# A change to a kernel

A Trainium2 kernel in raw Bass. Each change is traced through the code before it is run; then its result is given, and at the end why.

## The inputs

From the reference program:

~~~python
kernel_name = 'mk_xattn_ffn_d2_seqx_r8_36dc61'
~~~

The reference program's inputs, by name, type and shape:

~~~text
x: float32 [4, 256, 256]
ctx_512: float32 [4, 256, 64]
L0_xattn_Wq: float32 [64, 64]
L0_xattn_Wk: float32 [64, 64]
L0_xattn_gamma_raw: float32 []
L0_ffn_norm1_w: float32 [256]
L0_ffn_norm2_w: float32 [256]
L0_ffn_wq: float32 [256, 2048]
L0_ffn_wk: float32 [256, 512]
L0_ffn_wv: float32 [256, 512]
L0_ffn_wo: float32 [2048, 256]
L0_ffn_gate_w: float32 [256, 8]
L0_ffn_w1: float32 [8, 256, 512]
L0_ffn_w3: float32 [8, 256, 512]
L0_ffn_w2: float32 [8, 512, 256]
L1_ffn_ln1_w: float32 [256]
L1_ffn_wq: float32 [256, 2048]
L1_ffn_wk: float32 [256, 512]
L1_ffn_wv: float32 [256, 512]
L1_ffn_wo: float32 [2048, 256]
L1_ffn_ln2_w: float32 [256]
L1_ffn_gate_w: float32 [256, 8]
L1_ffn_w1: float32 [8, 256, 1024]
L1_ffn_w2: float32 [8, 1024, 256]
L1_ffn_w3: float32 [8, 256, 1024]
~~~

## The kernel

This version passes the check below. Parts that the changes do not touch are left out, as marked.

~~~python
from contextlib import ExitStack
import numpy as np
import concourse.bass as bass
from concourse import mybir
F32 = mybir.dt.float32
# ... lines 6 to 11 stand in the diff
P = 128
NB, S, D = 4, 256, 256
CD = 64
NT = NB * S // P
KB = D // P
TS = S // P
EPS = 1e-5
TOPK_SIM = int(S * 0.3)
ROUNDS = -(-TOPK_SIM // 8)
GH, GD = 4, 16
XKV, XG, XD = 8, 4, 8
XV = XD + 1
XR = 64
PARTS_K = (0, 1, 2, 0, 1, 0)
NE = 8
CF = 256
NSLOT = (2 * NB * S + NE * (P - 1)) // P
EW = KB * 2 * CF + CF // P * D
CHUNK_W = NE * EW
NEG = -1.0e30
QW, KW = 2048, 512
# ... lines 33 to 38 stand in the diff
        self.hd = QW // heads
        self.units = heads // 2
        self.kunits = kv // 2
        self.scale = float(1.0 / np.sqrt(self.hd))
        self.chunks = f // CF
        self.steps = self.chunks * NSLOT
LAYERS = [Layer(0, 16, 4, 512, True, ACT.Silu), Layer(1, 32, 8, 1024, False, ACT.Relu)]
# ... lines 46 to 48 left out
def constants():
# ... lines 50 to 54 left out
    half = P // 2
# ... lines 56 to 60 left out
    part = np.zeros(XR, np.int64)
    part[:len(PARTS_K) * XD] = np.repeat(PARTS_K, XD)
    c[:, C_M1] = np.tile(np.where(part >= 1, -1.0, 0.0), P // XR)
    c[:, C_M2] = np.tile(np.where(part == 2, -1.0, 0.0), P // XR)
    c[:, C_IOTA:C_IOTA + NE] = np.arange(NE)
    c[:, C_THR:C_THR + NT] = P * np.arange(NT)
# ... lines 67 to 72 stand in the diff
    qk = scratch("g_qk", [CD, 2 * S])
    sim = [[scratch(f"g_sim{i}_{u}", [P, S]) for u in range(TS)] for i in range(2)]
    sig = [[scratch(f"g_sig{i}_{u}", [P, S]) for u in range(TS)] for i in range(2)]
# ... lines 76 to 79 left out
    norm = scratch("g_norm", [P, TS, D])
# ... lines 81 to 99 left out
    with nc.Block() as block:
        @block.sync
        def _(sp):
            sp.dma_start(wqk[:], g["wqk_in"]).then_inc(loaded, 16)
            sp.dma_start(ctx_t[:], g["ctx_t_in"]).then_inc(loaded, 16)
# ... lines 105 to 117 stand in the diff
            nc.gpsimd.memset(g["zero"][:], 0.0).then_inc(zeroed, 1)
            pool.wait_ge(loaded, 48)
            pool.wait_ge(stats, 2 * NT + 1)
            nc.gpsimd.tensor_tensor(qd[:, 1, :], qd[:, 0, :], con[:, C_HALF:C_HALF + NT], ALU.pow).then_inc(rstd, 1)
        @block.tensor
        def _(pe):
# ... lines 124 to 135 left out
            for b in range(NB):
# ... lines 137 to 140 left out
                for u in range(TS):
                    for v in range(TS):
                        mm = nc.tensor.transpose(bank[3][:, v * S + u * P:v * S + (u + 1) * P],
                                                 left[u][:, v * P:(v + 1) * P], ident)
                mm.then_inc(a_t, 1)
        @block.scalar
        def _(act):
            scale = float(1.0 / (np.sqrt(GD) * GH))
            for b in range(NB):
                act.wait_ge(q_mm, b + 1)
                act.wait_ge(s_mm, b * TS)
                for i in range(2):
                    nc.scalar.activation(qk[:, i * S:(i + 1) * S], bank[0][i * CD:(i + 1) * CD, 0:S],
                                         ACT.Copy).then_inc(q_sb, 1)
                for u in range(TS):
                    act.wait_ge(s_mm, b * TS + u + 1)
                    if b >= 2:
                        act.wait_ge(pick, (b - 1) * QK)
                    nc.scalar.activation(sim[b % 2][u][:], psS[b % 2][u][:, 0:S], ACT.Copy, scale=scale).then_inc(s_sb, 1)
                    nc.scalar.activation(sig[b % 2][u][:], psS[b % 2][u][:, 0:S], ACT.Sigmoid, scale=scale).then_inc(s_sb, 1)
                if b == 0:
                    act.wait_ge(x_in, 32)
                    nc.scalar.activation(gam[:, 0:1], sm[:, W_GAM:W_GAM + 1], ACT.Sigmoid).then_inc(gate, 1)
        @block.vector
        def _(dve):
# ... lines 166 to 229 left out
    at = slice(tile, tile + 1) if isinstance(tile, int) else bass.ds(tile, 1)
    return nc.vector.bn_stats(g["stat"][:, at, :].rearrange("p o s -> p (o s)"),
                              g[source][:, at, :].rearrange("p o d -> p (o d)"))
class Norm:
    def __init__(self, nc, g, sem, tag, source, mode, weight=None, banks=()):
        self.nc, self.g, self.source, self.mode, self.weight, self.banks = nc, g, source, mode, weight, banks
        self.steps = sem(f"{tag}_steps")
# ... lines 237 to 240 left out
        self.first = NT + {"ln": 1, "rms": 3, "ln+rms": 4}[mode]
        self.scaled = self.first + {"ln": 1, "rms": 0, "ln+rms": 3}[mode]
        self.end = self.scaled + NT
# ... lines 244 to 248 left out
        qd, con, nc = self.g["qd"], self.g["con"], self.nc
# ... lines 250 to 254 left out
    def vector(self, dve):
        nc, g, mode, steps = self.nc, self.g, self.mode, self.steps
# ... lines 257 to 269 left out
        if mode == "ln+rms":
# ... lines 271 to 275 left out
            nc.vector.tensor_scalar(qd[:, 1, :], qd[:, 7, :], EPS, None, ALU.add).then_inc(steps, 1)
        dve.wait_ge(self.powed, 1)
        n = self.first
        if mode == "ln":
            nc.vector.scalar_tensor_tensor(out=qd[:, 5, :], in0=mean, scalar=-1.0, in1=qd[:, 2, :],
                                           op0=ALU.mult, op1=ALU.mult).then_inc(steps, 1)
            scale, shift = 2, 5
        elif mode == "ln+rms":
            nc.vector.tensor_tensor(qd[:, 4, :], qd[:, 2, :], qd[:, 3, :], ALU.mult).then_inc(steps, 1)
            nc.vector.scalar_tensor_tensor(out=qd[:, 6, :], in0=mean, scalar=-1.0, in1=qd[:, 2, :],
                                           op0=ALU.mult, op1=ALU.mult).then_inc(steps, 1)
            dve.wait_ge(steps, n + 1)
            nc.vector.scalar_tensor_tensor(out=qd[:, 5, :], in0=mean, scalar=-1.0, in1=qd[:, 4, :],
                                           op0=ALU.mult, op1=ALU.mult).then_inc(steps, 1)
# ... lines 290 to 292 left out
        dve.wait_ge(steps, self.scaled)
        for t in range(NT):
            if shift is None:
                nc.vector.tensor_scalar(xn[:, t, :], src[:, t, :], qd[:, scale, t:t + 1], None, ALU.mult).then_inc(steps, 1)
            else:
                nc.vector.tensor_scalar(xn[:, t, :], src[:, t, :], qd[:, scale, t:t + 1], qd[:, shift, t:t + 1],
                                        ALU.mult, ALU.add).then_inc(steps, 1)
    def tensor(self, pe):
        for q in range(NT // 4):
            pe.wait_ge(self.steps, self.rows(4 * q + 3))
            for k in range(KB):
                for j in range(4):
                    mm = self.nc.tensor.transpose(self.g["bank"][self.banks[q * KB + k]][:, j * P:(j + 1) * P],
                                                  self.g["xn"][:, 4 * q + j, k * P:(k + 1) * P],
                                                  self.g["con"][:, C_ID:C_ID + P])
                mm.then_inc(self.turned, 1)
    def scalar(self, act):
        for q in range(NT // 4):
            for k in range(KB):
                w = W_N + self.weight * KB + k
                act.wait_ge(self.turned, q * KB + k + 1)
# ... lines 314 to 339 stand in the diff
    idle = scratch(f"{tag}_idle", [P, 1])
    waited = sem(f"{tag}_waited")
    yb_ok = sem(f"{tag}_yb")
    proj = sem(f"{tag}_proj")
    v_mm = sem(f"{tag}_v_mm")
    v_sb = sem(f"{tag}_v_sb")
    taken = sem(f"{tag}_taken")
    ready = sem(f"{tag}_ready") if lay.rope else taken
    s_mm = sem(f"{tag}_s_mm")
    s_rd = sem(f"{tag}_s_rd")
    expd = sem(f"{tag}_exp")
    inv = sem(f"{tag}_inv")
    p_ok = sem(f"{tag}_p_ok")
    t_mm = sem(f"{tag}_t_mm")
# ... lines 354 to 396 stand in the diff
                    if u >= 1:
                        pe.wait_ge(s_rd, b * (4 * U) + 4 * u)
                    for i in range(2):
                        kv = (2 * u + i) // group
                        for r, (c0, n, _) in enumerate(parts):
                            if hd == P:
                                lhs, rhs = qT[u % 3][:, i, r * P:(r + 1) * P], kT[:, kv, 0:n]
                            else:
                                half = slice(i * hd, (i + 1) * hd)
                                lhs, rhs = qT[u % 3][half, 0, r * P:(r + 1) * P], kT[half, kv, 0:n]
                            mm = nc.tensor.matmul(psS[i][:, c0:c0 + n], lhs, rhs, start=True, stop=True)
                        mm.then_inc(s_mm, 1)
                def turn(u):
                    pe.wait_ge(p_ok, b * (4 * U) + 4 * u + 4)
                    for i in range(2):
                        if u >= 1:
                            pe.wait_ge(t_sb, b * (2 * U) + 2 * u - 1 + i)
                        else:
                            pe.wait_ge(v_sb, b * TS + 1 + i)
# ... lines 416 to 425 stand in the diff
                        nc.tensor.matmul(o, v[:, 0, kv * hd:(kv + 1) * hd], prT[u % 2][:, i, 0:2 * P],
                                         start=True, stop=False)
# ... lines 428 to 479 stand in the diff
                                act.wait_ge(s_rd, b * (4 * U) + 4 * u + 2 * i + r + 1)
                                p = pr[u % 3][:, i, c0:c0 + n]
# ... lines 482 to 502 stand in the diff
            return kT[:, 2 * n:2 * n + 2, :]
# ... lines 504 to 521 stand in the diff
                        dve.wait_ge(s_mm, b * (2 * U) + 2 * (n - KU - 2))
                    else:
                        dve.wait_ge(s_mm, b * (2 * U))
                    if not lay.rope:
# ... lines 526 to 532 stand in the diff
                    h = P // 2
                    nc.vector.tensor_tensor(dest(n), ps, cos.to_broadcast([P, 2, S]), ALU.mult).then_inc(taken, 1)
                    nc.vector.tensor_tensor(rot[n % 2][0:h], ps[h:P], sin[h:P].to_broadcast([h, 2, S]),
# ... lines 536 to 549 stand in the diff
                            dve.wait_ge(t_mm, b * (2 * U) + 2 * (u - 2))
                        dve.wait_ge(waited, b * (2 * U) + 2 * u + i)
                        nc.vector.memset(idle, 0.0).then_inc(waited, 1)
                        for r, (c0, n, m) in enumerate(parts):
                            k = 2 * i + r
# ... lines 555 to 570 stand in the diff
                tiles = slice(b * TS, (b + 1) * TS) if isinstance(b, int) else bass.ds(b * TS, TS)
                yt = y[:, tiles, :].rearrange("p t d -> p (t d)")
                nc.vector.tensor_tensor(yt, yt, psW[:], ALU.add).then_inc(w_rd, 1)
# ... lines 574 to 594 stand in the diff
        sp.wait_ge(stored, NB * 16)
    def scalar(act):
        for n in range(2 * NB):
# ... lines 598 to 601 left out
            nc.scalar.activation(part[b], rep[b], ACT.Copy).then_inc(rounded, 1)
    def vector(dve):
        for n in range(2 * NB):
            b = n % NB
            mask = con[:, C_M1:C_M1 + 1] if n < NB else con[:, C_M2:C_M2 + 1]
            dve.wait_ge(loaded[b], 16)
            dve.wait_ge(rounded, n + 1)
            if n >= NB:
# ... lines 610 to 616 stand in the diff
    logit = scratch(f"{tag}_logit", [P, NT, NE])
    best = scratch(f"{tag}_best", [P, NT, 8])
# ... lines 619 to 622 left out
    before = scratch(f"{tag}_before", [P, NT + 1, NE])
# ... lines 624 to 626 left out
    end = scratch(f"{tag}_end", [P, NE])
# ... lines 628 to 641 left out
    BEFORE = {}
    def bc(ap, shape):
# ... lines 644 to 655 stand in the diff
            n = 0
            def then(ins):
# ... lines 658 to 666 left out
            first = n - NT
            for t in range(NT):
                dve.wait_ge(step, first + t + 1)
# ... lines 670 to 718 left out
        def _(act):
            norm.scalar(act)
            act.wait_ge(step, BEFORE["gap"])
            nc.scalar.activation(wgt[:, 2, :], gap, ACT.Exp).then_inc(exp_ok, 1)
            if lay.n == 0:
                round_keys(act)
# ... lines 725 to 743 left out
        def _(pool):
            norm.pool(pool)
            pool.wait_ge(norm.steps, norm.end)
            for k in range(2):
                pool.wait_ge(slot_ok, k + 1)
                for t in range(NT):
                    nc.gpsimd.indirect_dma_start(
                        g["xs_dram"][lay.n], bass.IndirectOffsetOnAxis(ap=slot[k][:, t:t + 1], axis=0),
                        xn[:, t, :], None).then_inc(sent, 16)
            pool.wait_ge(sent, 2 * NT * 16)
def expert_phase(nc, g, sem, scratch, lay):
    con, sm, bank, ring, offs = (g[k] for k in ("con", "sm", "bank", "ring", "offs"))
# ... lines 756 to 782 left out
    psH, psT, psD = bank[0:2], bank[2:4], bank[4:6]
    with nc.Block() as block:
        @block.sync
        def _(sp):
            xs = g["xs_dram"][lay.n].rearrange("(t p) d -> p t d", p=P)
            for i, (a, z) in enumerate(PARTS):
                sp.dma_start(acc[:, a:z, :], xs[:, a:z, :]).then_inc(fetched[i], 16)
            for c in range(1, C):
                if c == 1:
                    sp.wait_ge(fetched[-1], 16)
                if c >= 2:
                    sp.wait_ge(dn_mm, (c - 1) * NSLOT)
                sp.dma_start(ring[:, c % 2 * CHUNK_W:(c % 2 + 1) * CHUNK_W], g["wm_in"][lay.n][c]).then_inc(loaded, 16)
            ys = g["ys_dram"][lay.n].rearrange("(t p) d -> p t d", p=P)
            for a, z in STORES:
                sp.wait_ge(added, (C - 1) * NSLOT + z)
                sp.dma_start(ys[:, a:z, :], acc[:, a:z, :]).then_inc(stored, 16)
            sp.wait_ge(stored, 16 * len(STORES))
        @block.gpsimd
        def _(pool):
            pool.wait_ge(turned, KB * len(GROUPS))
            nc.gpsimd.memset(acc, 0.0).then_inc(cleared, 1)
# ... lines 805 to 829 left out
            def turn(s, par):
                pe.wait_ge(hid_ok, s + 1)
                if not isinstance(s, int) or s >= 2:
                    pe.wait_ge(hidt_sb, s - 1)
                for k in range(FB):
                    mm = nc.tensor.transpose(psT[par][:, k * P:(k + 1) * P], hid[par][:, k * P:(k + 1) * P], ident)
                mm.then_inc(hidt_mm, 1)
# ... lines 837 to 873 left out
            def take(s, par):
                act.wait_ge(hidt_mm, s + 1)
                if not isinstance(s, int) or s >= 2:
                    act.wait_ge(dn_mm, s - 1)
                nc.scalar.activation(hidT[par].rearrange("p k t -> p (k t)"), psT[par][:, 0:CF], ACT.Copy).then_inc(hidt_sb, 1)
# ... lines 879 to 936 left out
    rows = [scratch(f"{tag}_rows{k}", [P, NT, D]) for k in range(2)]
    got = g["got"]
    add = sem(f"{tag}_add")
# ... lines 940 to 942 left out
        def _(pool):
            for t in range(NT):
                for k in range(2):
                    nc.gpsimd.indirect_dma_start(
                        rows[k][:, t, :], None, g["ys_dram"][lay.n],
                        bass.IndirectOffsetOnAxis(ap=slot[k][:, t:t + 1], axis=0)).then_inc(got[k][t // 2], 16)
        @block.vector
        def _(dve):
            for t in range(NT):
                nc.vector.tensor_tensor(x[:, t, :], x[:, t, :], y[:, t, :], ALU.add).then_inc(add, 1)
            n = NT
            for q in range(NT // 2):
                for k in range(2):
                    dve.wait_ge(got[k][q], 32 * (lay.n + 1))
                    for t in (2 * q, 2 * q + 1):
                        dve.wait_ge(add, t + 1 if k == 0 else n - 1)
                        nc.vector.scalar_tensor_tensor(out=x[:, t, :], in0=rows[k][:, t, :], scalar=wgt[:, k, t:t + 1],
                                                       in1=x[:, t, :], op0=ALU.mult, op1=ALU.add).then_inc(add, 1)
                        n += 1
                if lay.n == 0:
                    for t in (2 * q, 2 * q + 1):
                        dve.wait_ge(add, n - 1 + t % 2)
                        tile_stats(nc, g, "x", t)
        if lay.n == 1:
            @block.sync
            def _(sp):
                for q in range(NT // 2):
                    sp.wait_ge(add, NT + 4 * (q + 1))
                    sp.dma_start(g["out"][:, 2 * q:2 * q + 2, :], x[:, 2 * q:2 * q + 2, :]).then_inc(stored, 16)
                sp.wait_ge(stored, 16 * (NT // 2))
def cross_phase(nc, g, sem, scratch):
    con, bank, x, xn, keys = (g[k] for k in ("con", "bank", "x", "xn", "keys_dram"))
# ... lines 975 to 983 left out
    add = [scratch(f"x_add{i}", [P, 8 * TS, XD]) for i in range(2)]
    rinv = [scratch(f"x_rinv{i}", [P, 8 * TS]) for i in range(2)]
# ... lines 986 to 997 left out
    t_mm = sem("x_t_mm")
    t_sb = sem("x_t_sb")
# ... lines 1000 to 1003 left out
    expd = sem("x_exp")
    o_mm = sem("x_o_mm")
    o_sb = sem("x_o_sb")
    u_mm = sem("x_u_mm")
    fin = sem("x_fin")
    psS, psP, psT, psO, psU = bank[0:2], bank[2:4], bank[4], bank[5], bank[6]
    psT = psT[:].bitcast(BF16)
    UNITS = NB * XKV
    norm = Norm(nc, g, sem, "nx", "x", "ln")
# ... lines 1013 to 1029 left out
    with nc.Block() as block:
        @block.sync
        def _(sp):
# ... lines 1033 to 1038 left out
            for b in range(2):
                sp.wait_ge(split, 4 if b == 0 else 4 * NB)
                sp.wait_ge(spread, 2 if b == 0 else 2 * NB)
# ... lines 1042 to 1048 stand in the diff
                    fill(w, bass.ds(b * TS, TS), keys[bass.ds(b, 1), :, 2 * w:2 * w + 2, :].rearrange("o p h t -> (o p) h t"))
        @block.gpsimd
        def _(pool):
            norm.pool(pool)
# ... lines 1053 to 1057 left out
            def step(b, j):
                at = unit(b, j, 0)
                if at:
                    n, u, _ = at
                    rows = xslot[:, u // 2].rearrange("p t (h g c) -> p t h g c", h=2, g=XG)[:, :, u % 2]
# ... lines 1063 to 1065 left out
                    nc.gpsimd.tensor_tensor(part[0], nm, one, ALU.mult).then_inc(n_ok, 1)
                    pool.wait_ge(n_ok, n * 5 + 1)
                    nc.gpsimd.tensor_tensor(r[0], nm, part[0], ALU.subtract).then_inc(n_ok, 1)
                    pool.wait_ge(n_ok, n * 5 + 2)
                    nc.gpsimd.tensor_tensor(part[1], r[0], one, ALU.mult).then_inc(n_ok, 1)
                    pool.wait_ge(n_ok, n * 5 + 3)
                    nc.gpsimd.tensor_tensor(r[1], r[0], part[1], ALU.subtract).then_inc(n_ok, 1)
                    pool.wait_ge(n_ok, n * 5 + 4)
                    nc.gpsimd.tensor_tensor(part[2], r[1], one, ALU.mult).then_inc(n_ok, 1)
            sweep(pool, step)
        @block.vector
        def _(dve):
            nc.vector.tensor_copy(ident, con[:, C_ID:C_ID + P]).then_inc(vals_ok, 1)
            norm.vector(dve)
            def split_queries(b):
                tiles = slice(b * TS, (b + 1) * TS)
                xb = xn[:, tiles, :]
                dve.wait_ge(norm.steps, norm.rows(b * TS + TS - 1))
# ... lines 1084 to 1096 left out
            def step(b, j):
                at = unit(b, j, 0)
# ... lines 1099 to 1180 left out
        def _(pe):
            def step(b, j):
# ... lines 1183 to 1201 left out
                for q in range(4):
# ... lines 1203 to 1215 left out
                    if lessmax:
                        n, u, _ = lessmax
# ... lines 1218 to 1225 left out
                if back and back[1] % 2 == 0:
                    w = back[1] // 2
                    p = back[2] * PAIRS + w
                    pe.wait_ge(o_sb, p + 1)
                    if since(p, 1):
                        pe.wait_ge(fin, p * FIN)
                    for t in range(TS):
                        for h in range(2):
                            mm = nc.tensor.transpose(psU[:, (2 * t + h) * P:(2 * t + h + 1) * P],
                                                     osb[w % 2][:, h * S + t * P:h * S + (t + 1) * P], con[:, C_ID:C_ID + P])
                    mm.then_inc(u_mm, 1)
            def output(b, j):
                for m, lag in ((0, 6), (1, 7)):
                    at = unit(b, j, lag)
                    if at and at[1] % 2 == 0:
                        w = at[1] // 2
                        p = at[2] * PAIRS + w
                        pe.wait_ge(expd, p * 8 + (6, 8)[m])
                        if m == 0:
                            pe.wait_ge(vals_ok, p + 2)
                            if since(p, 1):
                                pe.wait_ge(o_sb, p)
                        for i in range(4):
                            mm = nc.tensor.matmul(psO[32 * i:32 * i + 32, :], vals[:, w, m, i // 2, :],
                                                  pT[(2 * w + i // 2) % 4][:, m, i % 2], start=(m == 0), stop=(m == TS - 1))
                        mm.then_inc(o_mm, 1)
            pe.wait_ge(vals_ok, 1)
            sweep(pe, step)
def program(nc, x_in, ctx_t, ctx_tok, ctx_rep, wqk, small, const, wa0, wa1, wm0, wm1, out):
    ctx = ExitStack()
    with ctx:
        def sb(name, shape, dt=F32):
            return ctx.enter_context(nc.sbuf_tensor(name, shape, dt))
        def sem(name):
            return ctx.enter_context(nc.semaphore(name))
        g = {
            "bank": [ctx.enter_context(nc.psum_tensor(f"bank{i}", [P, 512], F32)) for i in range(8)],
            "x": sb("x", [P, NT, D]),
            "y": sb("y", [P, NT, D]),
# ... lines 1265 to 1272 stand in the diff
            "mv": sb("mv", [P, NT, 2]),
            "qd": sb("qd", [P, 8, NT]),
            "slot": [sb(f"slot{k}", [P, NT], U32) for k in range(2)],
            "wgt": sb("wgt", [P, 3, NT]),
            "offs": sb("offs", [1, LAYERS[1].steps], I32),
            "x_in": x_in, "ctx_t_in": ctx_t, "ctx_tok_in": ctx_tok, "ctx_rep_in": ctx_rep, "wqk_in": wqk,
            "small_in": small, "const_in": const, "wa_in": [wa0, wa1], "wm_in": [wm0, wm1], "out": out,
# ... lines 1280 to 1312 stand in the diff
    def tiles(a):
        return a.reshape(-1, P, a.shape[-1]).transpose(1, 0, 2)
    def blocks(w):
        return w.reshape(-1, P, w.shape[-1]).transpose(1, 0, 2).reshape(P, -1)
# ... lines 1317 to 1327 left out
    rep = np.zeros((NB, P // XR, XR, XKV, S), np.float32)
    by_head = ctx_t.reshape(XKV, XD, NB, S).transpose(2, 1, 0, 3)
    rep[:, :, :len(PARTS_K) * XD] = np.tile(by_head, (1, len(PARTS_K), 1, 1))[:, None]
    rep[:, :, len(PARTS_K) * XD:len(PARTS_K) * XD + 3] = 1.0
    rep = rep.reshape(NB, P, XKV * S)
# ... lines 1333 to 1342 left out
    arrays, args = {}, []
    for name, a in data.items():
        arrays[name] = np.ascontiguousarray(a)
        args.append(nc.dram_tensor(name, a.shape, F32, kind="ExternalInput").ap())
# ... lines 1347 to 1350 left out
~~~

## The check

Each version is built for the chip and then run in the instruction-level simulator with its race detector on. The run must end, and the outputs must be finite and agree with the reference within bounds. A version can fail by a data race, a semaphore race, a deadlock, NaN or inf, wrong values, a read of memory that it has not written, or a refusal by the build. The simulator fills memory that was never written with NaN and refuses most reads of bytes that still belong to an earlier tile. The race detector takes semaphore waits and drains, with what follows from them, as order. Queue order serves between TensorE's matmuls and transposes, except in the row-tile case below; on another engine it does not order a compute instruction's write after an earlier compute instruction's read, whatever the distance. It also counts as data races, when nothing orders them, two engines on one PSUM bank and 32-partition quadrant, reads included; two matmuls from different row tiles of one tiling mode into one bank and quadrant; and two Pool instructions in which different Q7 cores both read or both write the same 16 partitions, the cores being counted from each operand's start partition. A wait on an engine's compute instruction covers its earlier compute instructions. Most reads of SBUF or PSUM bytes last written under another tensor's name are refused, padding included.

## Change 1, to the kernel above

~~~diff
--- before.py
+++ after.py
@@ -6,6 +6,7 @@
 I32 = mybir.dt.int32
 U32 = mybir.dt.uint32
 BF16 = mybir.dt.bfloat16
+F32R = mybir.dt.float32r
 ALU = mybir.AluOpType
 ACT = mybir.ActivationFunctionType
 AX_X = mybir.AxisListType.X
@@ -33,6 +34,8 @@
 OB = QW // P
 WK0, WV0, WO0 = KB * QW, KB * (QW + KW), KB * (QW + 2 * KW)
 WA = WO0 + OB * D
+PIECE = KB * 2 * KW
+PIECES = (WK0, 0, PIECE, WO0, WO0 + PIECE)
 class Layer:
     def __init__(self, n, heads, kv, f, rope, act):
         self.n, self.heads, self.kv, self.rope, self.act = n, heads, kv, rope, act
@@ -67,6 +70,9 @@
     c[:, C_TILE:C_TILE + 24] = np.arange(24)
     c[:, C_HALF:C_HALF + 2 * NT] = -0.5
     return c
+def load_pieces(sp, g, layer):
+    for p, dest in enumerate((g["stage"][0][:], g["stage"][1][:], g["y"][:].rearrange("p t d -> p (t d)"))):
+        sp.dma_start(dest, g["wa_in"][layer][:, PIECES[p]:PIECES[p] + PIECE]).then_inc(g["piece_loaded"][p], 16)
 def graph_phase(nc, g, sem, scratch):
     x, con, sm, mv, qd, bank = g["x"], g["con"], g["sm"], g["mv"], g["qd"], g["bank"]
     ident = con[:, C_ID:C_ID + P]
@@ -105,13 +111,12 @@
             sp.dma_start(con[:], g["const_in"]).then_inc(loaded, 16)
             sp.dma_start(sm[:], g["small_in"]).then_inc(x_in, 16)
             sp.dma_start(x[:], g["x_in"]).then_inc(x_in, 16)
-            sp.dma_start(g["wat"][:], g["wa_in"][0]).then_inc(g["wat_loaded"], 16)
+            load_pieces(sp, g, 0)
             sp.wait_ge(zeroed, 1)
             for n in range(2):
                 sp.dma_start(g["xs_dram"][n].rearrange("(t p) d -> p t d", p=P),
                              g["zero"][:].rearrange("p (o d) -> p o d", o=1).to_broadcast([P, NSLOT, D])
                              ).then_inc(stored, 16)
-            sp.dma_start(g["ring"][:, 0:CHUNK_W], g["wm_in"][0][0]).then_inc(g["ring_loaded"][0], 16)
             sp.wait_ge(stored, 32)
         @block.gpsimd
         def _(pool):
@@ -314,26 +319,31 @@
                 self.nc.scalar.activation(self.g["yT"][:, k, q * 4 * P:(q + 1) * 4 * P],
                                           self.g["bank"][self.banks[q * KB + k]][:], ACT.Copy,
                                           scale=self.g["sm"][:, w:w + 1]).then_inc(self.in_yt, 1)
+    def keep(self, act, free, value):
         if self.mode == "ln+rms":
             qd = self.g["qd"]
+            act.wait_ge(self.steps, self.end)
+            act.wait_ge(free, value)
             for t in range(NT):
                 self.nc.scalar.activation(self.g["y"][:, t, :], self.g[self.source][:, t, :], ACT.Identity,
                                           scale=qd[:, 2, t:t + 1], bias=qd[:, 6, t:t + 1]).then_inc(self.kept, 1)
 def attention_phase(nc, g, sem, scratch, lay):
-    con, bank, yT, y, wat = (g[k] for k in ("con", "bank", "yT", "y", "wat"))
+    con, bank, yT, y = (g[k] for k in ("con", "bank", "yT", "y"))
     ident = con[:, C_ID:C_ID + P]
     tag, hd, U, KU = f"a{lay.n}", lay.hd, lay.units, lay.kunits
     NPR = KU + U
     group = lay.heads // lay.kv
     W = 3 * P
-    yb = scratch(f"{tag}_yb", [P, KB, S])
+    wat = [scratch(f"{tag}_w{i}", [P, WA], F32R) for i in range(2)]
+    yb = [scratch(f"{tag}_yb{i}", [P, KB, S], F32R) for i in range(2)]
+    oT = [scratch(f"{tag}_oT{i}", [P, OB, S], F32R) for i in range(2)]
+    TERMS = ((0, 0), (0, 1), (1, 0))
     kT = scratch(f"{tag}_kT", [P, lay.kv, S])
     v = scratch(f"{tag}_v", [P, TS, KW])
-    qT = [scratch(f"{tag}_qT{i}", [P, 2, S]) for i in range(3)]
-    rot = [scratch(f"{tag}_rot{i}", [P, 2, S]) for i in range(2)]
+    qT = [scratch(f"{tag}_qT{i}", [P, 2 * hd // P, S]) for i in range(3)]
+    rot = [scratch(f"{tag}_rot{i}", [P, 2, S]) for i in range(2)] if lay.rope else None
     pr = [scratch(f"{tag}_p{i}", [P, 2, W]) for i in range(3)]
     prT = [scratch(f"{tag}_pT{i}", [P, 2, W]) for i in range(2)]
-    oT = scratch(f"{tag}_oT", [P, OB, S])
     nmax = [scratch(f"{tag}_nmax{i}", [P, 4]) for i in range(3)]
     total = [scratch(f"{tag}_sum{i}", [P, 4]) for i in range(3)]
     rinv = [scratch(f"{tag}_rinv{i}", [P, 4]) for i in range(3)]
@@ -354,43 +364,50 @@
     t_sb = sem(f"{tag}_t_sb")
     o_mm = sem(f"{tag}_o_mm")
     o_sb = sem(f"{tag}_o_sb")
+    o_lo = sem(f"{tag}_o_lo")
+    w_hi = sem(f"{tag}_w_hi")
+    w_lo0 = sem(f"{tag}_w_lo0")
+    w_lo = sem(f"{tag}_w_lo")
     w_mm = sem(f"{tag}_w_mm")
     w_rd = sem(f"{tag}_w_rd")
     psQ, psS, psT, psO, psW = [bank[0], bank[7]], bank[1:3], bank[3:5], bank[5], bank[6]
     norm = Norm(nc, g, sem, f"n{lay.n}", "x", "ln+rms", 2 * lay.n, banks=(1, 2, 5, 6))
+    landed = [g["stage"][0][:], g["stage"][1][:], y[:].rearrange("p t d -> p (t d)"), g["stage"][0][:], g["stage"][1][:]]
+    def high_part(act, p):
+        act.wait_ge(g["piece_loaded"][p], 16 * (lay.n + 1))
+        nc.scalar.activation(wat[0][:, PIECES[p]:PIECES[p] + PIECE], landed[p], ACT.Copy).then_inc(w_hi, 1)
+    def low_part(engine, p, done):
+        at = slice(PIECES[p], PIECES[p] + PIECE)
+        engine.wait_ge(g["piece_loaded"][p], 16 * (lay.n + 1))
+        engine.wait_ge(w_hi, p + 1)
+        engine.tensor_tensor(wat[1][:, at], landed[p], wat[0][:, at].bitcast(F32), ALU.subtract).then_inc(done, 1)
     TK = 3 if lay.rope else 1
     parts = [(0, P, C_MASK + P), (P, 2 * P, C_MASK)]
     with nc.Block() as block:
-        if lay.n == 1:
-            @block.sync
-            def _(sp):
-                sp.dma_start(g["ring"][:, 0:CHUNK_W], g["wm_in"][1][0]).then_inc(g["ring_loaded"][1], 16)
+        @block.sync
+        def _(sp):
+            for p, first in ((3, w_lo0), (4, w_lo)):
+                sp.wait_ge(first, 1)
+                sp.dma_start(landed[p], g["wa_in"][lay.n][:, PIECES[p]:PIECES[p] + PIECE]
+                             ).then_inc(g["piece_loaded"][p], 16)
         @block.tensor
         def _(pe):
             norm.tensor(pe)
-            pe.wait_ge(g["wat_loaded"], 16 * (lay.n + 1))
-            def batch(b, first):
-                def project(n):
+            pe.wait_ge(w_lo0, 1)
+            def batch(b, first, last):
+                def project(n, b=b):
                     if n >= 2:
                         pe.wait_ge(taken, b * (NPR * TK) + (n - 1) * TK)
                     elif n == 0:
                         pe.wait_ge(taken, b * (NPR * TK))
                     for i in range(2):
-                        if n >= KU:
-                            cols = 2 * (n - KU) + i
-                            w = lambda k: wat[:, k * QW + cols * P:k * QW + (cols + 1) * P]
-                        else:
-                            h = 2 * n + i
-                            w = lambda k: wat[:, WK0 + k * KW + h * hd:WK0 + k * KW + (h + 1) * hd]
-                        if n >= KU and hd < P:
-                            if i == 1:
-                                continue
-                            w = lambda k: wat[:, k * QW + (n - KU) * P:k * QW + (n - KU + 1) * P]
-                        for half in range(P // hd if n < KU else 1):
-                            rows = slice(half * hd, (half + 1) * hd) if n < KU else slice(0, P)
-                            for k in range(KB):
-                                mm = nc.tensor.matmul(psQ[n % 2][rows, i * S:(i + 1) * S], w(k), yb[:, k, :],
-                                                      start=(k == 0), stop=(k == KB - 1))
+                        if hd < P and i == 1:
+                            continue
+                        for k in range(KB):
+                            at = WK0 + k * KW + 2 * n * hd + i * P if n < KU else k * QW + 2 * (n - KU) * hd + i * P
+                            for wp, xp in TERMS:
+                                mm = nc.tensor.matmul(psQ[n % 2][:, i * S:(i + 1) * S], wat[wp][:, at:at + P], yb[xp][:, k, :],
+                                                      start=(k == 0 and wp + xp == 0), stop=(k == KB - 1 and wp == 1))
                     mm.then_inc(proj, 1)
                 def scores(u):
                     pe.wait_ge(ready, b * NPR + KU + u + 1)
@@ -416,10 +433,12 @@
                         for j in range(3):
                             mm = nc.tensor.transpose(psT[i][:, j * P:(j + 1) * P], pr[u % 3][:, i, j * P:(j + 1) * P], ident)
                         mm.then_inc(t_mm, 1)
-                def values(u):
+                def values(u, first=first):
                     pe.wait_ge(t_sb, b * (2 * U) + 2 * u + 2)
                     if u >= 1:
-                        pe.wait_ge(o_sb, b * U + u)
+                        pe.wait_ge(o_lo, b * U + u)
+                    elif not first:
+                        pe.wait_ge(o_lo, b * U)
                     for i in range(2):
                         kv = (2 * u + i) // group
                         o = psO[:, i * S:(i + 1) * S] if hd == P else psO[i * hd:(i + 1) * hd, 0:S]
@@ -428,52 +447,73 @@
                         mm = nc.tensor.matmul(o[:, P:2 * P], v[:, 1, kv * hd:(kv + 1) * hd], prT[u % 2][:, i, 2 * P:3 * P],
                                               start=False, stop=True)
                     mm.then_inc(o_mm, 1)
-                pe.wait_ge(yb_ok, b + 1)
-                for n in range(KU):
-                    project(n)
-                for t in range(TS):
-                    pe.wait_ge(t_sb, b * (2 * U))
-                    for k in range(KB):
-                        mm = nc.tensor.matmul(psT[t][:, 0:KW], yb[:, k, t * P:(t + 1) * P],
-                                              wat[:, WV0 + k * KW:WV0 + (k + 1) * KW], start=(k == 0), stop=(k == KB - 1))
-                    mm.then_inc(v_mm, 1)
-                project(KU)
-                project(KU + 1)
-                pe.wait_ge(norm.in_yt, 2 * KB)
-                for u in range(U + 2):
+                def all_values(b):
+                    for t in range(TS):
+                        pe.wait_ge(t_sb, b * (2 * U))
+                        for k in range(KB):
+                            for wp, xp in TERMS:
+                                mm = nc.tensor.matmul(psT[t][:, 0:KW], yb[xp][:, k, t * P:(t + 1) * P],
+                                                      wat[wp][:, WV0 + k * KW:WV0 + (k + 1) * KW],
+                                                      start=(k == 0 and wp + xp == 0), stop=(k == KB - 1 and wp == 1))
+                        mm.then_inc(v_mm, 1)
+                if first:
+                    pe.wait_ge(yb_ok, 2)
+                    for n in range(KU):
+                        project(n)
+                    all_values(b)
+                    pe.wait_ge(w_lo, 2)
+                    project(KU)
+                    project(KU + 1)
+                    pe.wait_ge(norm.in_yt, 2 * KB)
+                for u in range(U + 3):
                     if u < U:
                         scores(u)
                     if u + 2 < U:
                         project(KU + u + 2)
                     if u < TS and not first:
                         output(b - 1, u)
-                    if 1 <= u <= U:
-                        turn(u - 1)
-                    if u >= 2:
-                        values(u - 2)
+                    if 2 <= u < U + 2:
+                        turn(u - 2)
+                    if u > U and not last:
+                        project(KU + u - U - 1, b + 1)
+                    if u >= 3:
+                        values(u - 3)
+                    if u == U and not last:
+                        pe.wait_ge(yb_ok, 2 * b + 4)
+                        for n in range(KU):
+                            project(n, b + 1)
+                if not last:
+                    all_values(b + 1)
             def output(b, t):
                 if t == 0:
                     pe.wait_ge(w_rd, b)
-                    pe.wait_ge(o_sb, b * U + U)
+                    pe.wait_ge(o_lo, b * U + U)
+                    pe.wait_ge(w_lo, 4)
                 for c in range(OB):
-                    mm = nc.tensor.matmul(psW[:, t * D:(t + 1) * D], oT[:, c, t * P:(t + 1) * P],
-                                          wat[:, WO0 + c * D:WO0 + (c + 1) * D], start=(c == 0), stop=(c == OB - 1))
+                    for wp, xp in TERMS:
+                        mm = nc.tensor.matmul(psW[:, t * D:(t + 1) * D], oT[xp][:, c, t * P:(t + 1) * P],
+                                              wat[wp][:, WO0 + c * D:WO0 + (c + 1) * D],
+                                              start=(c == 0 and wp + xp == 0), stop=(c == OB - 1 and wp == 1))
                 if t == TS - 1:
                     mm.then_inc(w_mm, 1)
-            batch(0, True)
-            with pe.Fori(1, NB) as b:
-                batch(b, False)
+            batch(0, True, False)
+            with pe.Fori(1, NB - 1) as b:
+                batch(b, False, False)
+            batch(NB - 1, False, True)
             for t in range(TS):
                 output(NB - 1, t)
         @block.scalar
         def _(act):
+            for p in range(3):
+                high_part(act, p)
             norm.scalar(act)
-            with act.Fori(0, NB) as b:
+            norm.keep(act, w_lo, 2)
+            def batch(b, first):
                 for t in range(TS):
                     act.wait_ge(v_mm, b * TS + t + 1)
                     act.wait_ge(o_mm, b * U)
                     nc.scalar.activation(v[:, t, :], psT[t][:], ACT.Copy).then_inc(v_sb, 1)
-                for u in range(U + 2):
+                for u in range(U + 3):
                     if u < U:
                         for i in range(2):
                             for r, (c0, n, _) in enumerate(parts):
@@ -482,21 +522,26 @@
                                 k = 2 * i + r
                                 nc.scalar.activation(p, p, ACT.Exp, scale=-1.0, bias=nmax[u % 3][:, k:k + 1],
                                                      accum_out=total[u % 3][:, k:k + 1]).then_inc(expd, 1)
-                    if 1 <= u <= U:
+                    if 2 <= u < U + 2:
                         for i in range(2):
-                            act.wait_ge(t_mm, b * (2 * U) + 2 * (u - 1) + i + 1)
-                            if u >= 3:
-                                act.wait_ge(o_mm, b * U + u - 2)
-                            nc.scalar.activation(prT[(u - 1) % 2][:, i, :], psT[i][:, 0:W], ACT.Copy).then_inc(t_sb, 1)
-                    if u >= 2:
-                        act.wait_ge(o_mm, b * U + u - 1)
-                        if u == 2:
+                            act.wait_ge(t_mm, b * (2 * U) + 2 * (u - 2) + i + 1)
+                            if u >= 4:
+                                act.wait_ge(o_mm, b * U + u - 3)
+                            nc.scalar.activation(prT[u % 2][:, i, :], psT[i][:, 0:W], ACT.Copy).then_inc(t_sb, 1)
+                    if u >= 3:
+                        act.wait_ge(o_mm, b * U + u - 2)
+                        if u == 3:
                             act.wait_ge(w_mm, b)
                         if hd == P:
-                            nc.scalar.activation(oT[:, 2 * (u - 2):2 * (u - 1), :].rearrange("p h s -> p (h s)"), psO[:],
+                            nc.scalar.activation(oT[0][:, 2 * (u - 3):2 * (u - 2), :].rearrange("p h s -> p (h s)"), psO[:],
                                                  ACT.Copy).then_inc(o_sb, 1)
                         else:
-                            nc.scalar.activation(oT[:, u - 2, :], psO[:, 0:S], ACT.Copy).then_inc(o_sb, 1)
+                            nc.scalar.activation(oT[0][:, u - 3, :], psO[:, 0:S], ACT.Copy).then_inc(o_sb, 1)
+                    if first and u in (3, 4):
+                        high_part(act, u)
+            batch(0, True)
+            with act.Fori(1, NB) as b:
+                batch(b, False)
         def dest(n):
             if n >= KU:
                 return qT[(n - KU) % 3][:]
@@ -504,18 +549,31 @@
         @block.gpsimd
         def _(pool):
             norm.pool(pool)
-            if lay.rope:
-                with pool.Fori(0, NB) as b:
-                    for n in range(NPR):
-                        pool.wait_ge(taken, b * (NPR * TK) + n * TK + TK)
-                        nc.gpsimd.tensor_tensor(dest(n), dest(n), rot[n % 2][:], ALU.add).then_inc(ready, 1)
+            low_part(pool, 0, w_lo0)
+            def rope(b, n):
+                if lay.rope:
+                    pool.wait_ge(taken, b * (NPR * TK) + n * TK + TK)
+                    nc.gpsimd.tensor_tensor(dest(n), dest(n), rot[n % 2][:], ALU.add).then_inc(ready, 1)
+            def batch(b, first, last):
+                if first:
+                    for n in range(KU + 2):
+                        rope(b, n)
+                for u in range(U - 2):
+                    rope(b, KU + u + 2)
+                if not last:
+                    for n in range(KU + 2):
+                        rope(b + 1, n)
+            batch(0, True, False)
+            with pool.Fori(1, NB - 1) as b:
+                batch(b, False, False)
+            batch(NB - 1, False, True)
         @block.vector
         def _(dve):
             cos = con[:, C_COS:C_COS + S].rearrange("p (o s) -> p o s", o=1)
             sin = con[:, C_SIN:C_SIN + S].rearrange("p (o s) -> p o s", o=1)
             norm.vector(dve)
-            def batch(b, first):
-                def take(n):
+            def batch(b, first, last):
+                def take(n, b=b):
                     dve.wait_ge(proj, b * NPR + n + 1)
                     ps = psQ[n % 2][:].rearrange("p (i s) -> p i s", i=2)
                     if n >= KU + 3:
@@ -526,7 +584,11 @@
                         if n >= KU:
                             nc.vector.tensor_copy(qT[(n - KU) % 3][:, 0, :], psQ[n % 2][:, 0:S]).then_inc(taken, 1)
                         else:
-                            nc.vector.tensor_copy(dest(n), ps).then_inc(taken, 1)
+                            for i in range(2):
+                                for half in range(2):
+                                    cp = nc.vector.tensor_copy(kT[half * hd:(half + 1) * hd, 2 * n + i, :],
+                                                               psQ[n % 2][i * hd:(i + 1) * hd, 0:S])
+                            cp.then_inc(taken, 1)
                         return
                     if n >= 2:
                         dve.wait_ge(ready, b * NPR + n - 1)
@@ -536,14 +598,41 @@
                                             ALU.mult).then_inc(taken, 1)
                     nc.vector.tensor_tensor(rot[n % 2][h:P], ps[0:h], sin[0:h].to_broadcast([h, 2, S]),
                                             ALU.mult).then_inc(taken, 1)
-                dve.wait_ge(norm.in_yt, (b // 2 + 1) * KB)
-                dve.wait_ge(v_mm, b * TS)
-                nc.vector.tensor_copy(yb[:], yT[:, :, bass.ds(b * S, S)]).then_inc(yb_ok, 1)
-                for n in range(KU + 2):
-                    take(n)
+                def features(b, first):
+                    dve.wait_ge(norm.in_yt, (b // 2 + 1) * KB)
+                    dve.wait_ge(v_mm, b * TS)
+                    ybT = yT[:, :, bass.ds(b * S, S)] if not first else yT[:, :, 0:S]
+                    nc.vector.tensor_copy(yb[0], ybT).then_inc(yb_ok, 1)
+                    dve.wait_ge(yb_ok, 2 * b + 1)
+                    nc.vector.tensor_tensor(yb[1], ybT, yb[0].bitcast(F32), ALU.subtract).then_inc(yb_ok, 1)
+                def divide(u):
+                    dve.wait_ge(expd, b * (4 * U) + 4 * u + 4)
+                    nc.vector.reciprocal(rinv[u % 3][:], total[u % 3][:]).then_inc(inv, 1)
+                    dve.wait_ge(inv, b * U + u + 1)
+                    for i in range(2):
+                        for r, (c0, n, _) in enumerate(parts):
+                            k = 2 * i + r
+                            p = pr[u % 3][:, i, c0:c0 + n]
+                            nc.vector.tensor_scalar(p, p, rinv[u % 3][:, k:k + 1], None, ALU.mult).then_inc(p_ok, 1)
+                def low_output(u):
+                    dve.wait_ge(o_sb, b * U + u + 1)
+                    o = oT[0][:, 2 * u:2 * u + 2, :].rearrange("p h s -> p (h s)") if hd == P else oT[0][:, u, :]
+                    low = oT[1][:, 2 * u:2 * u + 2, :].rearrange("p h s -> p (h s)") if hd == P else oT[1][:, u, :]
+                    ps = psO[:] if hd == P else psO[:, 0:S]
+                    nc.vector.tensor_tensor(low, ps, o.bitcast(F32), ALU.subtract).then_inc(o_lo, 1)
+                if first:
+                    features(0, True)
+                    low_part(dve, 1, w_lo)
+                    low_part(dve, 2, w_lo)
+                    for n in range(KU + 2):
+                        take(n)
                 for u in range(U):
                     if u == TS and not first:
                         add_output(b - 1)
+                    if u >= 4:
+                        low_output(u - 4)
+                    if first and u in (4, 5):
+                        low_part(dve, u - 1, w_lo)
                     for i in range(2):
                         dve.wait_ge(s_mm, b * (2 * U) + 2 * u + i + 1)
                         if u >= 3:
@@ -555,16 +644,23 @@
                             nc.vector.tensor_tensor_reduce(pr[u % 3][:, i, c0:c0 + n], psS[i][:, c0:c0 + n],
                                                            con[:, m:m + n], -lay.scale, 3.0e38, ALU.add, ALU.min,
                                                            nmax[u % 3][:, k:k + 1]).then_inc(s_rd, 1)
+                    if u >= 1:
+                        divide(u - 1)
                     if u + 2 < U:
                         take(KU + u + 2)
-                    dve.wait_ge(expd, b * (4 * U) + 4 * u + 4)
-                    nc.vector.reciprocal(rinv[u % 3][:], total[u % 3][:]).then_inc(inv, 1)
-                    dve.wait_ge(inv, b * U + u + 1)
-                    for i in range(2):
-                        for r, (c0, n, _) in enumerate(parts):
-                            k = 2 * i + r
-                            p = pr[u % 3][:, i, c0:c0 + n]
-                            nc.vector.tensor_scalar(p, p, rinv[u % 3][:, k:k + 1], None, ALU.mult).then_inc(p_ok, 1)
+                    if u == U - 1 and not last:
+                        features(b + 1, False)
+                low_output(U - 4)
+                divide(U - 1)
+                low_output(U - 3)
+                if not last:
+                    for n in range(KU):
+                        take(n, b + 1)
+                low_output(U - 2)
+                if not last:
+                    for n in range(KU, KU + 2):
+                        take(n, b + 1)
+                low_output(U - 1)
             def add_output(b):
                 dve.wait_ge(norm.kept, NT)
                 dve.wait_ge(w_mm, b + 1)
@@ -574,21 +670,23 @@
                 dve.wait_ge(w_rd, b + 1)
                 for t in range(TS):
                     tile_stats(nc, g, "y", b * TS + t)
-            batch(0, True)
-            with dve.Fori(1, NB) as b:
-                batch(b, False)
+            batch(0, True, False)
+            with dve.Fori(1, NB - 1) as b:
+                batch(b, False, False)
+            batch(NB - 1, False, True)
             add_output(NB - 1)
 def key_rows(nc, g, sem, scratch):
     con = g["con"]
-    rep = [g["wat"][:, b * XKV * S:(b + 1) * XKV * S] for b in range(NB)]
+    rep = [scratch(f"k_rep{b}", [P, XKV * S]) for b in range(NB)]
     part = [scratch(f"k_part{b}", [P, XKV * S // 2]).bitcast(BF16) for b in range(NB)]
     loaded = [sem(f"k_loaded{b}") for b in range(NB)]
     rounded = sem("k_rounded")
     left = sem("k_left")
     stored = sem("k_stored")
-    def transfer(sp):
+    def fetch(sp):
         for b in range(NB):
             sp.dma_start(rep[b], g["ctx_rep_in"][b]).then_inc(loaded[b], 16)
+    def store(sp):
         for b in range(NB):
             sp.wait_ge(left, NB + b + 1)
             sp.dma_start(g["keys_dram"][b].rearrange("p h t -> p (h t)"), part[b]).then_inc(stored, 16)
@@ -610,7 +708,7 @@
                 dve.wait_ge(left, b + 1)
             nc.vector.scalar_tensor_tensor(out=rep[b] if n < NB else part[b], in0=part[b], scalar=mask, in1=rep[b],
                                            op0=ALU.mult, op1=ALU.add).then_inc(left, 1)
-    return transfer, scalar, vector
+    return fetch, store, scalar, vector
 def route_phase(nc, g, sem, scratch, lay):
     con, sm, bank, yT, xn, slot, wgt, offs = (g[k] for k in ("con", "sm", "bank", "yT", "xn", "slot", "wgt", "offs"))
     tag = f"r{lay.n}"
@@ -644,12 +742,15 @@
         return ap.to_broadcast(shape)
     norm = Norm(nc, g, sem, f"m{lay.n}", "y", "rms", 2 * lay.n + 1, banks=(2, 3, 4, 5))
     if lay.n == 0:
-        move_keys, round_keys, split_keys = key_rows(nc, g, sem, scratch)
+        fetch_keys, store_keys, round_keys, split_keys = key_rows(nc, g, sem, scratch)
     with nc.Block() as block:
-        if lay.n == 0:
-            @block.sync
-            def _(sp):
-                move_keys(sp)
+        @block.sync
+        def _(sp):
+            if lay.n == 0:
+                fetch_keys(sp)
+            sp.dma_start(g["ring"][:, 0:CHUNK_W], g["wm_in"][lay.n][0]).then_inc(g["ring_loaded"][lay.n], 16)
+            if lay.n == 0:
+                store_keys(sp)
         @block.vector
         def _(dve):
             norm.vector(dve)
@@ -1042,7 +1143,7 @@
                 if b == 0:
                     for w in range(PAIRS):
                         fill(w, slice(0, TS), keys[0, :, 2 * w:2 * w + 2, :])
-                    sp.dma_start(g["wat"][:], g["wa_in"][1]).then_inc(g["wat_loaded"], 16)
+                    load_pieces(sp, g, 1)
             with sp.Fori(1, NB) as b:
                 for w in range(PAIRS):
                     sp.wait_ge(p_mm, b * (4 * XKV) + 4 * (2 * w + 2 - XKV))
@@ -1265,8 +1366,6 @@
             "yT": sb("yT", [P, KB, NT * P]),
             "con": sb("con", [P, C_END]),
             "sm": sb("sm", [P, W_END]),
-            "wat": sb("wat", [P, WA]),
-            "ring": sb("ring", [P, 2 * CHUNK_W]),
             "xn": sb("xn", [P, NT, D]),
             "zero": sb("zero", [P, D]),
             "stat": sb("stat", [P, NT, 6]),
@@ -1280,33 +1379,37 @@
             "xs_dram": [nc.dram_tensor(f"xs{n}", (NSLOT * P, D), F32, kind="Internal").ap() for n in range(2)],
             "ys_dram": [nc.dram_tensor(f"ys{n}", (NSLOT * P, D), F32, kind="Internal").ap() for n in range(2)],
             "keys_dram": nc.dram_tensor("keys", (NB, P, XKV, S), BF16, kind="Internal").ap(),
-            "wat_loaded": sem("wat_loaded"),
+            "piece_loaded": [sem(f"piece_loaded{p}") for p in range(len(PIECES))],
             "got": [[sem(f"got{k}_{t}") for t in range(NT // 2)] for k in range(2)],
             "ring_loaded": [sem(f"ring_loaded{n}") for n in range(2)],
         }
-        def phase(f, *args, home=None):
+        def phase(f, *args, give_back=False):
             with ExitStack() as own:
-                at, stop = home[1:] if home else (0, 0)
-                used = [at]
-                def scratch(name, shape, dt=F32):
-                    n = int(np.prod(shape[1:]))
-                    if used[0] + n > stop or dt != F32:
-                        return own.enter_context(nc.sbuf_tensor(name, shape, dt))[:]
-                    flat = g[home[0]][0:shape[0], used[0]:used[0] + n]
-                    used[0] += n
-                    if len(shape) == 2:
-                        return flat
-                    axes = "abcd"[:len(shape) - 1]
-                    return flat.rearrange(f"p ({' '.join(axes)}) -> p {' '.join(axes)}", **dict(zip(axes, shape[1:])))
-                f(nc, g, sem, scratch, *args)
-        spare = ("ring", CHUNK_W, 2 * CHUNK_W)
-        phase(graph_phase)
-        plan = [(attention_phase, LAYERS[0]), (route_phase, LAYERS[0]), (expert_phase, LAYERS[0]),
-                (combine_phase, LAYERS[0]), (cross_phase,), (attention_phase, LAYERS[1]),
-                (route_phase, LAYERS[1]), (expert_phase, LAYERS[1]), (combine_phase, LAYERS[1])]
-        for f, *args in plan:
-            home = {expert_phase: ("wat", 0, WA), cross_phase: ("ring", 0, 2 * CHUNK_W)}.get(f, spare)
-            phase(f, *args, home=home)
+                sems = []
+                def own_sem(name):
+                    sems.append(own.enter_context(nc.semaphore(name)))
+                    return sems[-1]
+                f(nc, g, own_sem if give_back else sem,
+                  lambda name, shape, dt=F32: own.enter_context(nc.sbuf_tensor(name, shape, dt))[:], *args)
+                if give_back:
+                    with nc.Block() as block:
+                        @block.gpsimd
+                        def _(pool):
+                            for s in sems:
+                                pool.sem_clear(s)
+        for n, lay in enumerate(LAYERS):
+            with ExitStack() as shared:
+                g["stage"] = [shared.enter_context(nc.sbuf_tensor(f"stage{n}_{i}", [P, PIECE], F32)) for i in range(2)]
+                if n == 0:
+                    phase(graph_phase)
+                else:
+                    phase(cross_phase)
+                phase(attention_phase, lay, give_back=(n == 0))
+            with ExitStack() as shared:
+                g["ring"] = shared.enter_context(nc.sbuf_tensor(f"ring{n}", [P, 2 * CHUNK_W], F32))
+                phase(route_phase, lay)
+                phase(expert_phase, lay)
+            phase(combine_phase, lay)
 def kernel(**inputs):
     import concourse.bacc as _bacc
     from concourse.bass_utils import run_bass_kernel_spmd as _run
~~~

### Trace

1. Hunks in order.
- F32R, PIECE and PIECES are new; `load_pieces` loads three pieces into stage[0], stage[1] and y.
- Graph sync loads pieces and drops the ring load.
- Norm's copy to y becomes `keep(act, free, value)`.
- Attention gets wat, yb and oT as high/low F32R pairs, a smaller qT for layer 1, rot only with rope, and semaphores o_lo, w_hi, w_lo0, w_lo.
- PE uses three-term matmuls, runs turn at lag 2 and values at lag 3, and starts batch b+1 inside batch b. ACT, Pool and DVE are reshaped to match.
- `key_rows` is split and has its own buffers. The route phase loads ring. Cross loads layer 1's pieces.
- The program allocates stage and ring by scope and clears attention 0's semaphores.

2. Pieces. KB=2, QW=2048 and KW=512 give PIECE=2048, WK0=4096, WV0=5120, WO0=6144, WA=10240. Piece 0 is 4096..6144 (K and V), 1 and 2 are 0..4096 (Q), 3 and 4 are 6144..10240. All of wat is covered.

3. Space, attention 0, bytes per partition: x, y, yT, xn 32768; zero 1024; stage 16384; wat 81920; yb 4096; oT 32768; kT 4096; v 4096; qT 6144; rot 4096; pr 9216; prT 6144. The sum is 202752. stat, mv, qd, slot, wgt, offs and the small statistics add about 1190, giving about 203940. The Trainium skill's SBUF page gives about 208 KiB usable, 212992. About 9050 remain for con and sm, whose widths are left out. The printed con uses (identity 128, cos and sin 512, mask 256, under 100 others) come to about 4 KiB. No overflow is shown. Layer 1 adds 4096 for kT and loses 3072 and 4096, so it is smaller. Route and expert lose the 40 KiB wat; cross loses wat and ring and gains 16 KiB.

4. Is a landing buffer overwritten too early? Piece 3 goes to stage[0] after w_lo0=1. Pool raises that after `wait_ge(w_hi, 1)`, so both readers are done. Piece 4 waits for w_lo=1, raised by DVE after w_hi=2. y is rewritten by `norm.keep(act, w_lo, 2)`; DVE's second increment follows w_hi=3 and its own read of y. ACT's own read is covered through the same chain. `piece_loaded` counts 16 then 32 with waits of `16 * (lay.n + 1)`, and these semaphores are not cleared. Closed.

5. Start. ACT does three high parts, then norm.scalar. DVE's features(0) needs in_yt=2; PE needs w_lo0=1 and yb_ok=2, then w_lo=2 before Q. DVE does both low parts before its takes, and they need only w_hi=2 and 3. ACT's keep waits for w_lo=2, which does not depend on a later ACT instruction. No cycle. Norm banks 5 and 6 are guarded by in_yt=4.

6. Projection. Layer 1 K: hd=64, `at` = 4096+k*512+128n, 128 columns, so head 2n is on rows 0..63 and 2n+1 on 64..127. DVE copies each to both halves of kT[:, 2n+i]. Q reads (n-KU)*128, as before. Flags: start is true only at k=0 with (0,0), stop at the last k with (1,0). The two column halves of a bank run one after the other, so the bit clear that the Trainium skill's PSUM page describes loses no partial sum. Both operands of each changed matmul are F32R written by ACT, DVE or Pool; the subtraction reads a 4-byte bitcast. Pool's operands are all SBUF.

7. Can features(b+1) overwrite yb in use? v_mm>=(b+1)*TS covers V(b). The last Q projection, NPR-1, was taken at DVE u=U-3 through `proj`, before features at u=U-1. PE waits for `2 * b + 4`, which equals 2(b+2). The write of yb[0] after DVE's own earlier read is also covered, since PE waited for that yb_ok before the projections DVE waited on. Closed.

8. Middle of batch 0, layer 0, U=8. DVE u=5: low_output(1) needs o_sb=2, given by ACT u=4 after values(1) at PE u=4. That values call needs o_lo=1, made at DVE u=4. DVE u=4 low_part(3) needs w_hi=4, made at ACT u=3. ACT u=4's exp needs s_rd of unit 4, which follows low_part(3) on DVE, and ACT's high_part(4), at the end of its u=4 step, gives the w_hi=5 that low_part(4) at DVE u=5 waits for. No cycle. PE turn(u-2) needs divide(u-2), done at DVE u-1 after s_rd(u-1).

9. Tail. PE u=U: values(U-3) needs low_output(U-4), the first call after DVE's loop. Then K projections of b+1; n>=2 in layer 1 needs take(0,b+1), which follows divide(U-1) and low_output(U-3), whose o_sb comes from that values call. PE u=U+1: project(KU), values(U-2) with o_lo=U-2. PE u=U+2: project(KU+1) needs all K takes, already made, then values(U-1). DVE's Q takes and low_output(U-1) follow. No cycle. low_output totals U per batch: 4+4 for U=8, 12+4 for U=16.

10. Reuse. prT[u%2] is rewritten after o_mm=b*U+u-3, units through u-4: right. pr[u%3] waits for t_mm of unit u-3; at the start of a batch the previous low_output(U-1) implies o_mm and all turns. rinv has the same cover, since PE's turn waited for p_ok. Scores at u=0 write banks 1 and 2 after PE's turn(U-1) waited for the last p_ok, later than every s_rd. kT and qT takes of b+1 wait for s_mm=(b+1)*2U. rot at n=0 and 1 has no ready wait, but s_mm implies every ready of batch b.

11. PSUM bank 5: ACT reads, then DVE reads after o_sb, then PE writes after o_lo, including `elif not first`. Banks 3 and 4: V(b+1) waits for t_sb=(b+1)*2U, and turn(0) waits for v_sb. Bank 6: w_rd, w_mm. oT[0] waits for w_mm=b at u=3; oT[1] follows it through o_sb. V copies wait for o_mm=b*U. All closed.

12. Pool rope order over batches stays n=0..NPR-1. Its loop is empty for layer 1; nothing printed makes that a fault. Clearing takes place in its own Block after attention; both DMAs there signal piece_loaded, which is not in the cleared list. The Block's closing synchronisation is not printed, but the kernel's phases rest on it for reuse.

13. Ring is written in route under its own name and read in expert; stage names last from load to attention. rep and part have their own tensors, fetched before use. Whether graph touches y is left out; attention's norm is its first printed writer in the old code.

14. No fault was met. The riskiest new access is the rewrite of yb ahead of the next batch, closed by the take of projection NPR-1 together with `dve.wait_ge(v_mm, b * TS)`. What remains is the unseen widths of con and sm and the semaphore clearing. The forecast is a pass.

Verdict before the run: it passes the check (chance of passing: 77 in 100).

### Result

The version passed the check.

## Why change 1 passed

A near version was refused by the build:

~~~text
ValueError: I-2444 (InstTensorTensor): ins[0], tensor 'bank5', is in PSUM, which the Pool engine (nc.gpsimd) cannot read or write, and the compiler refuses it. Issue this instruction on nc.vector or nc.scalar, or give it a tensor in SBUF
  line 549, in attention_phase: @block.gpsimd
  line 579, in _: batch(0, True, False)
  line 569, in batch: low_output(b, u - 4)
  line 562, in low_output: nc.gpsimd.tensor_tensor(low, ps, o.bitcast(F32), ALU.subtract).then_inc(o_lo, 1)
~~~

From that version to this one:

~~~diff
--- before.py
+++ after.py
@@ -555,26 +555,13 @@
                     pool.wait_ge(taken, b * (NPR * TK) + n * TK + TK)
                     nc.gpsimd.tensor_tensor(dest(n), dest(n), rot[n % 2][:], ALU.add).then_inc(ready, 1)
-            def low_output(b, u):
-                pool.wait_ge(o_sb, b * U + u + 1)
-                o = oT[0][:, 2 * u:2 * u + 2, :].rearrange("p h s -> p (h s)") if hd == P else oT[0][:, u, :]
-                low = oT[1][:, 2 * u:2 * u + 2, :].rearrange("p h s -> p (h s)") if hd == P else oT[1][:, u, :]
-                ps = psO[:] if hd == P else psO[:, 0:S]
-                nc.gpsimd.tensor_tensor(low, ps, o.bitcast(F32), ALU.subtract).then_inc(o_lo, 1)
             def batch(b, first, last):
                 if first:
                     for n in range(KU + 2):
                         rope(b, n)
-                for u in range(U):
-                    if u >= 4:
-                        low_output(b, u - 4)
-                    if u + 2 < U:
-                        rope(b, KU + u + 2)
-                low_output(b, U - 4)
-                low_output(b, U - 3)
-                low_output(b, U - 2)
+                for u in range(U - 2):
+                    rope(b, KU + u + 2)
                 if not last:
                     for n in range(KU + 2):
                         rope(b + 1, n)
-                low_output(b, U - 1)
             batch(0, True, False)
             with pool.Fori(1, NB - 1) as b:
@@ -628,4 +615,10 @@
                             p = pr[u % 3][:, i, c0:c0 + n]
                             nc.vector.tensor_scalar(p, p, rinv[u % 3][:, k:k + 1], None, ALU.mult).then_inc(p_ok, 1)
+                def low_output(u):
+                    dve.wait_ge(o_sb, b * U + u + 1)
+                    o = oT[0][:, 2 * u:2 * u + 2, :].rearrange("p h s -> p (h s)") if hd == P else oT[0][:, u, :]
+                    low = oT[1][:, 2 * u:2 * u + 2, :].rearrange("p h s -> p (h s)") if hd == P else oT[1][:, u, :]
+                    ps = psO[:] if hd == P else psO[:, 0:S]
+                    nc.vector.tensor_tensor(low, ps, o.bitcast(F32), ALU.subtract).then_inc(o_lo, 1)
                 if first:
                     features(0, True)
@@ -637,4 +630,6 @@
                     if u == TS and not first:
                         add_output(b - 1)
+                    if u >= 4:
+                        low_output(u - 4)
                     if first and u in (4, 5):
                         low_part(dve, u - 1, w_lo)
@@ -656,8 +651,15 @@
                     if u == U - 1 and not last:
                         features(b + 1, False)
+                low_output(U - 4)
                 divide(U - 1)
+                low_output(U - 3)
                 if not last:
-                    for n in range(KU + 2):
+                    for n in range(KU):
                         take(n, b + 1)
+                low_output(U - 2)
+                if not last:
+                    for n in range(KU, KU + 2):
+                        take(n, b + 1)
+                low_output(U - 1)
             def add_output(b):
                 dve.wait_ge(norm.kept, NT)
~~~

The low half of the attention output needs the unrounded sum, which in this kernel exists only in bank 5, so whichever engine computes it directly from bank 5 must reach PSUM. The passing version keeps that subtraction on the Vector engine: `nc.vector.tensor_tensor(low, ps, o.bitcast(F32), ALU.subtract).then_inc(o_lo, 1)`, with `ps` a view of `psO`.

The near version issued the same operation as `nc.gpsimd.tensor_tensor`. Its message names ins[0], tensor 'bank5', as PSUM that Pool cannot read or write. The Trainium skill's PSUM page gives the same rule. The refusal came at build, before any ordering mattered.

Putting the work on Vector places it in a queue that PE and ACT also wait for. `dve.wait_ge(o_sb, b * U + u + 1)` orders the read after ACT's read of bank 5. `pe.wait_ge(o_lo, b * U + u)` and its `elif not first` branch keep PE off the bank until the subtraction is done. `low_output(U - 2)` sits after the K takes and before the Q takes, so PE's last `values` calls and its early projections for `b + 1` can both proceed. The pass agrees with that order. No run shows what another placement would do.

The Pool operands in `low_part` and `rope` are SBUF tensors.

On a chip. No chip run of this version is shown, and a pass in the simulator leaves that open.

The trace in hindsight. The forecast was right. Step 6 ("Pool's operands are all SBUF") closes the near version's fault, and steps 9 and 11 close the new Vector placement and the sharing of bank 5. Step 3's attention sum recounts to 202752 bytes. Its remark that "Route and expert lose the 40 KiB wat" is incomplete: four `rep` tensors (32768 bytes per partition in all) and the scratch that lived in `wat` or the spare half of `ring` now need their own space. Step 3 also rested on unseen widths of `con` and `sm`, step 12 on the Block's closing synchronisation, and step 13 on whether the graph phase touches y. The pass settles these doubts for the check. Step 14 ranked the rewrite of yb as the riskiest access, not the engine of the bank 5 read.

To carry over. When a change adds a residual taken from a PSUM accumulator, check first that the engine issuing it can reach PSUM. Then check that the accumulator's next writer waits for that read, and that its place in the engine's queue closes no cycle with work started early for the next batch.
